# A change to a kernel

A Trainium2 kernel in raw Bass. Each change is traced through the code before it is run; then its result is given, and at the end why.

## The inputs

From the reference program:

~~~python
kernel_name = 'mk_macaron_d1_jaxref_r8_7181f5'
~~~

The reference program's inputs, by name, type and shape:

~~~text
L0_attn_x: float32 [8, 512, 128]
L0_attn_W_q: float32 [128, 128]
L0_attn_W_k: float32 [128, 128]
L0_attn_W_v: float32 [128, 128]
L0_attn_W_o: float32 [128, 128]
L0_ffn_ln1_g: float32 [128]
L0_ffn_ln1_b: float32 [128]
L0_ffn_Wqkv: float32 [128, 384]
L0_ffn_bqkv: float32 [384]
L0_ffn_Wo: float32 [128, 128]
L0_ffn_bo: float32 [128]
L0_ffn_ln2_g: float32 [128]
L0_ffn_ln2_b: float32 [128]
L0_ffn_gate_w: float32 [128, 8]
L0_ffn_W1: float32 [8, 128, 512]
L0_ffn_b1: float32 [8, 512]
L0_ffn_W2: float32 [8, 512, 128]
L0_ffn_b2: float32 [8, 128]
L0_ffn_rW1: float32 [128, 512]
L0_ffn_rb1: float32 [512]
L0_ffn_rW2: float32 [512, 128]
L0_ffn_rb2: float32 [128]
L0_ffn_coef_w: float32 [128, 2]
L0_ffn_coef_b: float32 [2]
~~~

## The kernel

This version passes the check below. Parts that the changes do not touch are left out, as marked.

~~~python
from contextlib import ExitStack
import concourse.bass as bass
# ... lines 3 to 8 stand in the diff
P = 128
BATCH, SEQ, D = 8, 512, 128
HEADS, DH = 16, 8
TOKENS = BATCH * SEQ
TILES = TOKENS // P
TPB = SEQ // P
EXPERTS, FFN = 8, 512
FC = FFN // P
PARTS = 3
EPS = 1e-5
SCALE = float(DH) ** -0.5
Q_SLOTS = [(0, 3), (0, 2), (0, 1)]
K_SLOTS = [0, 0, 0, 1, 1, 2]
SLOT_ROWS = DH * len(K_SLOTS)
# ... lines 23 to 28 stand in the diff
    return ap.unsqueeze(2).to_broadcast([ap.shape[0], ap.shape[1], n])
class Core:
    def __init__(self, nc, ctx, args):
        def sb(name, shape, dt=F32):
            return ctx.enter_context(nc.sbuf_tensor(name, shape, dt))
        self.nc, self.a = nc, args
        self.x_tok = sb("x_tok", [P, TILES, D])
        self.y_tok = sb("y_tok", [P, TILES, D])
        self.x_feat = sb("x_feat", [P, TOKENS])
        self.q_stack = [sb(f"q_stack{i}", [P, HEADS, SEQ], BF16) for i in range(2)]
        self.k_stack = [sb(f"k_stack{i}", [P, HEADS, SEQ], BF16) for i in range(2)]
        self.ident = sb("ident", [P, P])
        self.ones_row = sb("ones_row", [1, P])
        self.w_qkv = sb("w_qkv", [P, 3 * D])
        self.b_qk = sb("b_qk", [P, 2])
        self.b_v = sb("b_v", [1, D])
        self.w_o = sb("w_o", [P, D])
        self.b_o = sb("b_o", [1, D])
# ... lines 47 to 56 stand in the diff
        self.q_dram = dram("q_dram", [BATCH, HEADS, PARTS, DH, SEQ], BF16)
        self.k_dram = dram("k_dram", [BATCH, HEADS, PARTS, DH, SEQ], BF16)
# ... lines 59 to 64 stand in the diff
    def end_layer(self):
        self.nc.clear_and_free_semaphores(self.sems)
        self.nc.all_engine_barrier()
        self.sems = []
def setup(k):
    nc, a = k.nc, k.a
    with ExitStack() as ctx:
# ... lines 72 to 77 stand in the diff
            (k.w_qkv[:], a["w_qkv"]), (k.b_qk[:], a["b_qk"]),
            (k.b_v[:], a["b_v"]), (k.w_o[:], a["w_o"]), (k.b_o[:], a["b_o"]),
# ... lines 80 to 94 stand in the diff
            pool.wait_ge(filled, 1)
            pool.affine_select(out=k.ident[:], in_=k.ident[:], compare_op=ALU.not_equal, fill=1.0,
                               base=0, pattern=[[-1, P]], channel_multiplier=1).then_inc(filled, 1)
            pool.wait_ge(filled, 2)
# ... lines 99 to 114 stand in the diff
    TC = TILES // C
    with ExitStack() as ctx:
        def sb(n, shape):
            return ctx.enter_context(nc.sbuf_tensor(f"{name}_{n}", shape, F32))
        total, var, sd, r, t = (sb(n, [P, TILES]) for n in ("total", "var", "sd", "r", "t"))
        square = sb("square", [P, 2, TC, D])
        done, centered, squared, summed, rooted = (
            k.sem(f"{name}_{n}")
            for n in ("done", "centered", "squared", "summed", "rooted"))
        block = ctx.enter_context(nc.Block())
        @block.scalar
        def _(act):
            for c in range(C):
                act.wait_ge(centered, c + 1)
                if c >= 2:
                    act.wait_ge(summed, c - 1)
                act.activation(square[:, c % 2], dst[:, c * TC:(c + 1) * TC, :],
                               ACT.Square).then_inc(squared, 1)
            act.wait_ge(summed, C + 1)
            act.activation(sd[:], var[:], ACT.Sqrt).then_inc(rooted, 1)
        @block.vector
        def _(dve):
            n = 0
            for c in range(C):
                dve.tensor_reduce(total[:, c * TC:(c + 1) * TC], src[:, c * TC:(c + 1) * TC, :],
                                  AX.X, ALU.add).then_inc(done, 1)
            n += C
            dve.wait_ge(done, n)
            dve.tensor_scalar(total[:], total[:], -1.0 / D, None, ALU.mult).then_inc(done, 1)
            n += 1
            dve.wait_ge(done, n)
            for c in range(C):
                s = slice(c * TC, (c + 1) * TC)
                dve.tensor_tensor(dst[:, s, :], src[:, s, :], bcast_free(total[:, s], D),
                                  ALU.add).then_inc(centered, 1)
            for c in range(C):
                dve.wait_ge(squared, c + 1)
                dve.tensor_reduce(var[:, c * TC:(c + 1) * TC], square[:, c % 2], AX.X,
                                  ALU.add).then_inc(summed, 1)
            dve.wait_ge(summed, C)
            dve.tensor_scalar(var[:], var[:], 1.0 / D, EPS, ALU.mult, ALU.add).then_inc(summed, 1)
            dve.wait_ge(summed, C + 1)
            dve.wait_ge(rooted, 1)
            dve.reciprocal(r[:], sd[:]).then_inc(done, 1)
            for out, x0, x1 in ((t, r, r), (t, t, var)):
                n += 1
                dve.wait_ge(done, n)
                dve.tensor_tensor(out[:], x0[:], x1[:], ALU.mult).then_inc(done, 1)
            n += 1
            dve.wait_ge(done, n)
            dve.tensor_scalar(t[:], t[:], -0.5, 1.5, ALU.mult, ALU.add).then_inc(done, 1)
            n += 1
            dve.wait_ge(done, n)
            dve.tensor_tensor(r[:], r[:], t[:], ALU.mult).then_inc(done, 1)
# ... lines 169 to 171 left out
            for c in range(C):
                s = slice(c * TC, (c + 1) * TC)
                dve.tensor_tensor(dst[:, s, :], dst[:, s, :], bcast_free(r[:, s], D),
                                  ALU.mult).then_inc(done, 1)
            dve.wait_ge(done, n + C)
def to_features(k, src, gain, bias, name):
    nc = k.nc
    with ExitStack() as ctx:
        ps = ctx.enter_context(nc.psum_tensor(f"{name}_ps", [P, BATCH, SEQ], F32))
        turned = k.sem(f"{name}_turned")
        moved = k.sem(f"{name}_moved")
        block = ctx.enter_context(nc.Block())
        @block.tensor
        def _(pe):
            for t in range(TILES):
                last = pe.transpose(ps[:, t // TPB, (t % TPB) * P:(t % TPB + 1) * P], src[:, t, :],
                                    k.ident[:])
                if t % TPB == TPB - 1:
                    last.then_inc(turned, 1)
        @block.scalar
        def _(act):
            for b in range(0, BATCH, 2):
                act.wait_ge(turned, b + 1)
                act.activation(k.x_feat[:, b * SEQ:(b + 1) * SEQ], ps[:, b], ACT.Identity,
                               scale=gain, bias=bias).then_inc(moved, 1)
        @block.vector
        def _(dve):
            for b in range(1, BATCH, 2):
                dve.wait_ge(turned, b + 1)
                dve.tensor_scalar(k.x_feat[:, b * SEQ:(b + 1) * SEQ], ps[:, b], gain, bias,
                                  ALU.mult, ALU.add).then_inc(moved, 1)
            dve.wait_ge(moved, BATCH)
def project(k, rope, name):
    nc = k.nc
    RING = 3
    with ExitStack() as ctx:
        def sb(n, shape, dt=F32):
            return ctx.enter_context(nc.sbuf_tensor(f"{name}_{n}", shape, dt))
        def sem(n):
            return k.sem(f"{name}_{n}")
        ps = ctx.enter_context(nc.psum_tensor(f"{name}_ps", [P, RING, 2, SEQ], F32))
# ... lines 213 to 217 left out
        projected, taken, whole, first, less1, second, third = map(sem, (
# ... lines 219 to 221 left out
        if rope:
            table = sb("table", [P, 2, SEQ])
            turn = sb("turn", [P, 2, 2, SEQ])
            t_loaded, rotated = map(sem, ("t_loaded", "rotated"))
        block = ctx.enter_context(nc.Block())
        items = [(b, s) for b in range(BATCH) for s in range(2)]
        @block.sync
        def _(sp):
            if rope:
                sp.dma_start(table[:], k.a["rope"].rearrange("s p t -> p s t")).then_inc(t_loaded, 16)
                sp.wait_ge(t_loaded, 16)
            for n, (b, s) in enumerate(items):
                sp.wait_ge(third, n + 1)
                for i in range(PARTS):
                    sp.dma_start((k.q_dram, k.k_dram)[s][b, :, i],
                                 part[:, n % 2, i, :]).then_inc(stored[n % 2], 16)
                if s == 1:
                    sp.wait_ge(v_moved, b + 1)
                    sp.dma_start(k.v_dram[b], v_out[:, b % 2].rearrange("p t h w -> p (t h w)")
                                 ).then_inc(v_stored[b % 2], 16)
            for i in range(2):
                sp.wait_ge(stored[i], 16 * PARTS * BATCH)
                sp.wait_ge(v_stored[i], 16 * BATCH // 2)
        @block.tensor
        def _(pe):
            for n, (b, s) in enumerate(items):
# ... lines 248 to 257 left out
                if s == 0:
                    if b >= 2:
                        pe.wait_ge(v_moved, b - 1)
                    for t in range(TPB):
                        out = ps_v[:, b % 2, t * P:(t + 1) * P]
                        xt = x[:, t * P:(t + 1) * P]
                        if rope:
                            last = pe.matmul(out, xt, k.a_w[:, 4, :], start=True, stop=True)
# ... lines 266 to 318 left out
        def _(pool):
            for n in range(len(items)):
                if rope:
                    pool.wait_ge(rotated, n + 1)
                    pool.wait_ge(taken, n + 1)
                    if n >= 2:
                        pool.wait_ge(less1, n - 1)
                    pool.tensor_tensor(full[:, n % 2], turn[:, n % 2, 0], turn[:, n % 2, 1],
                                       ALU.add).then_inc(whole, 1)
                pool.wait_ge(second, n + 1)
                pool.tensor_tensor(part[:, n % 2, 2, :], rest[:, n % 2], part[:, n % 2, 1, :],
                                   ALU.subtract).then_inc(third, 1)
def attend(k, name):
# ... lines 332 to 336 left out
    RING = 3
    TURN = (HM + TPB, MAXES + 1)
    LOADS = len(Q_SLOTS) + len(K_SLOTS)
    with ExitStack() as ctx:
        def sb(n, shape, dt=F32):
            return ctx.enter_context(nc.sbuf_tensor(f"{name}_{n}", shape, dt))
        def pb(n, shape):
            return ctx.enter_context(nc.psum_tensor(f"{name}_{n}", shape, F32))
        def sem(n):
            return k.sem(f"{name}_{n}")
# ... lines 347 to 359 left out
        loaded = [sem("loaded0"), sem("loaded1")]
# ... lines 361 to 368 left out
        block = ctx.enter_context(nc.Block())
# ... lines 370 to 446 left out
        def _(pe):
# ... lines 448 to 471 left out
            def score_keys(r, par, w):
                b2 = r - 1
# ... lines 474 to 481 left out
                for i in range(2):
                    kt = 2 * half + i
                    last = pe.matmul(ps_k[:, w % 2, i], k.k_stack[1 - par][:, head, kt * P:(kt + 1) * P],
                                     k.q_stack[1 - par][:, head, :], start=True, stop=True)
                last.then_inc(k_scored, 1)
            def apply_v(r, par, v, i):
                b2 = r - 1
# ... lines 489 to 496 left out
                for g in range(4):
                    last = pe.matmul(
# ... lines 499 to 503 left out
            def one(r, par, pass1, pass2):
# ... lines 505 to 523 left out
        def _(dve):
            dve.memset(ps_o[:], 0.0).then_inc(o_zeroed, 1)
            def invert(count):
                dve.wait_ge(d_loaded, 16 * GROUPS * count)
                dve.reciprocal(den[:], den[:]).then_inc(d_inverted, 1)
            def one(r, par, pass1, pass2):
                for n in range(MAXES):
                    if pass1:
                        dve.wait_ge(q_scored, MAXES * r + n + 1)
                        dve.tensor_reduce(maxes[:, n:n + 1], ps_q[:, (n + (n >= TURN[0])) % RING], AX.X,
                                          ALU.max).then_inc(q_maxed, 1)
                    if guard_first(r) and n == 12:
                        invert(r - 1)
            rounds(dve, one)
            invert(BATCH)
        @block.scalar
        def _(act):
            def move_o(r, j):
                b2 = r - 1
                act.wait_ge(pv_done, 8 * b2 + 2 * j + 2)
                if j == 0 and guard_first(r):
                    act.wait_ge(o_divided, b2)
                act.copy(o_sb[:, j, :], ps_o[:]).then_inc(o_moved, 1)
            def move_max(r, half, later):
# ... lines 548 to 550 left out
                act.mul(m_row[:], ps_q[0:HM, TURN[half] % RING, 0:P], -1.0).then_inc(m_first, 1)
# ... lines 552 to 556 left out
            def one(r, par, pass1, pass2):
                for h in range(HEADS):
                    if pass2:
                        b2 = r - 1
                        for w in (2 * h, 2 * h + 1):
                            act.wait_ge(k_scored, UNITS * b2 + w + 1)
                            if w % 4 == 0 and (w >= 8 or guard_first(r)):
                                act.wait_ge(pv_done, 8 * b2 + w // 4 - 1)
# ... lines 565 to 576 left out
        def _(pool):
            def split(r, half):
                idx = 2 * r + half
                pool.wait_ge(m_moved, idx + 1)
                pool.tensor_tensor(m_rest[:], m_row[:], m_part[:, half, 0, :],
                                   ALU.subtract).then_inc(m_less, 1)
                pool.tensor_tensor(m_part[:, half, 1, :], m_row[:], m_part[:, half, 0, :],
                                   ALU.subtract).then_inc(m_second, 1)
                pool.wait_ge(m_less, idx + 1)
                pool.wait_ge(m_second, idx + 1)
                pool.tensor_tensor(m_part[:, half, 2, :], m_rest[:], m_part[:, half, 1, :],
                                   ALU.subtract).then_inc(m_split, 1)
            def divide(count):
                pool.wait_ge(n_loaded, 16 * GROUPS * count)
                pool.wait_ge(d_spread, 16 * count)
                pool.tensor_tensor(k.x_feat[:, bass.ds((count - 1) * SEQ, SEQ)], o_num[:], o_den[:],
                                   ALU.mult).then_inc(o_divided, 1)
            def one(r, par, pass1, pass2):
                if guard_first(r):
                    divide(r - 1)
                if pass1:
                    split(r, 0)
                    split(r, 1)
            rounds(pool, one)
            divide(BATCH)
            pool.wait_ge(o_divided, BATCH)
def output(k, w, bias, dst, name):
    nc = k.nc
    with ExitStack() as ctx:
        ps = ctx.enter_context(nc.psum_tensor(f"{name}_ps", [P, BATCH, SEQ], F32))
        multiplied = k.sem(f"{name}_multiplied")
        added = k.sem(f"{name}_added")
        block = ctx.enter_context(nc.Block())
        @block.tensor
        def _(pe):
            for t in range(TILES):
                out = ps[:, t // TPB, (t % TPB) * P:(t % TPB + 1) * P]
                last = pe.matmul(out, k.x_feat[:, t * P:(t + 1) * P], w, start=True, stop=bias is None)
                if bias is not None:
                    last = pe.matmul(out, k.ones_row[:], bias, start=False, stop=True)
                if t % TPB == TPB - 1:
                    last.then_inc(multiplied, 1)
        @block.vector
        def _(dve):
            for b in range(BATCH):
                d = dst[:, b * TPB:(b + 1) * TPB, :].rearrange("p t d -> p (t d)")
# ... lines 623 to 679 stand in the diff
            def link(ins):
                nonlocal n
                n += 1
# ... lines 683 to 802 stand in the diff
        stored = k.sem("stored")
        block = ctx.enter_context(nc.Block())
        @block.sync
        def _(sp):
            sp.dma_start(out.rearrange("b (t p) d -> p (b t) d", p=P), k.x_tok[:]).then_inc(stored, 16)
            sp.wait_ge(stored, 16)
def ffn_layer(k, name):
    layernorm(k, k.x_tok, k.y_tok, f"{name}_outer")
    with k.nc.sbuf_tensor(f"{name}_z", [P, TILES, D], F32) as z:
        layernorm(k, k.y_tok, z, f"{name}_ln1")
        to_features(k, z, k.ln[:, 0:1], k.ln[:, 1:2], f"{name}_t1")
    project(k, False, f"{name}_proj")
    attend(k, f"{name}_att")
    output(k, k.w_o[:], k.b_o[:], k.y_tok, f"{name}_out")
# ... lines 817 to 824 stand in the diff
        layernorm(k, k.x_tok, z, f"{name}_ln")
        to_features(k, z, 1.0, 0.0, f"{name}_t")
    project(k, True, f"{name}_proj")
    attend(k, f"{name}_att")
    output(k, k.a_w[:, 5, :], None, k.x_tok, f"{name}_out")
# ... lines 830 to 838 left out
def rope_tables():
# ... lines 840 to 844 left out
    sin = np.sin(angles).astype(np.float32).T
    cos = np.cos(angles).astype(np.float32).T
    both = np.zeros((2, HEADS, DH // 2, 2, SEQ), np.float32)
    both[0, :, :, 0] = cos
    both[0, :, :, 1] = cos
# ... lines 850 to 855 stand in the diff
    from concourse.bass_utils import run_bass_kernel_spmd
# ... lines 857 to 862 stand in the diff
        "a_w": np.stack([wq.T, swapped(wq).T, wk.T, swapped(wk).T, g["attn_W_v"].T, g["attn_W_o"].T]),
        "rope": rope_tables(),
        "ln": np.stack([g["ffn_ln1_g"], g["ffn_ln1_b"], g["ffn_ln2_g"], g["ffn_ln2_b"]], 1),
# ... lines 866 to 875 stand in the diff
    for name, a in arrays.items():
        feeds[f"in_{name}"] = np.ascontiguousarray(a)
        args[name] = nc.dram_tensor(f"in_{name}", a.shape, F32, kind="ExternalInput").ap()
    out = nc.dram_tensor("out", (BATCH, SEQ, D), F32, kind="ExternalOutput").ap()
    macaron(nc, args, out)
    r = run_bass_kernel_spmd(nc, [feeds], core_ids=[0])
    return r.results[0]["out"]
~~~

## The check

Each version is built for the chip and then run in the instruction-level simulator with its race detector on. The run must end, and the outputs must be finite and agree with the reference within bounds. A version can fail by a data race, a semaphore race, a deadlock, NaN or inf, wrong values, a read of memory that it has not written, or a refusal by the build. The simulator fills memory that was never written with NaN and refuses most reads of bytes that still belong to an earlier tile.

## Change 1, to the kernel above

~~~diff
--- before.py
+++ after.py
@@ -3,6 +3,8 @@
 from concourse import mybir
 F32 = mybir.dt.float32
 BF16 = mybir.dt.bfloat16
+I32 = mybir.dt.int32
+U32 = mybir.dt.uint32
 ALU = mybir.AluOpType
 ACT = mybir.ActivationFunctionType
 AX = mybir.AxisListType
@@ -23,6 +25,12 @@
 MAX_ROW = 96
 VW = DH + 1
 HALF = HEADS // 2
+ROWS = 256
+SLOTS = TOKENS // ROWS + EXPERTS - 1
+W2_AT = FFN
+B1_AT = W2_AT + FC * D
+B2_AT = B1_AT + FC
+PACK = B2_AT + D
 def guard_first(r):
     return not (isinstance(r, int) and r <= 1)
 def bcast_free(ap, n):
@@ -47,10 +55,14 @@
         self.ln = sb("ln", [P, 4])
         self.a_w = sb("a_w", [P, 6, D])
         self.gate_w = sb("gate_w", [P, EXPERTS + 2])
-        self.gate_b = sb("gate_b", [1, EXPERTS + 2])
-        self.b_down = sb("b_down", [EXPERTS + 1, D])
-        self.w_token = sb("w_token", [P, TILES, EXPERTS + 1])
+        self.gate_b = sb("gate_b", [P, EXPERTS + 2])
+        self.marks = sb("marks", [P, 2, P])
+        self.before_ones = sb("before_ones", [P, P], BF16)
+        self.all_ones = sb("all_ones", [P, P], BF16)
         self.rank = sb("rank", [P, EXPERTS])
+        self.up_to = sb("up_to", [P, EXPERTS, EXPERTS])
+        self.row_marks = sb("row_marks", [P, TOKENS // ROWS])
+        self.slot_marks = sb("slot_marks", [1, SLOTS])
         def dram(name, shape, dt):
             return nc.dram_tensor(name, shape, dt).ap()
         self.sems = []
@@ -59,6 +71,8 @@
         self.v_dram = dram("v_dram", [BATCH, P, TPB * HEADS * VW], F32)
         self.o_dram = dram("o_dram", [P, TPB * SEQ], F32)
         self.d_dram = dram("d_dram", [HEADS, SEQ], F32)
+        self.sorted_dram = dram("sorted_dram", [SLOTS * ROWS, D], F32)
+        self.done_dram = dram("done_dram", [SLOTS * ROWS, D], F32)
     def sem(self, name):
         self.sems.append(self.nc.alloc_semaphore(name))
         return self.sems[-1]
@@ -72,6 +86,8 @@
         loaded = k.sem("loaded")
         zeroed = k.sem("zeroed")
         filled = k.sem("filled")
+        rows_zeroed = k.sem("rows_zeroed")
+        zero = ctx.enter_context(nc.sbuf_tensor("zero", [P, ROWS], F32))
         block = ctx.enter_context(nc.Block())
         loads = [
             (k.x_tok[:], a["x"].rearrange("b (t p) d -> p (b t) d", p=P)),
@@ -80,15 +96,19 @@
             (k.ln[:], a["ln"]),
             (k.a_w[:], a["a_w"].rearrange("w i o -> i w o")),
             (k.gate_w[:, 0:EXPERTS], a["gate_w"]), (k.gate_w[:, EXPERTS:], a["coef_w"]),
-            (k.b_down[0:EXPERTS, :], a["b2"]), (k.b_down[EXPERTS:, :], a["rb2"]),
+            (k.gate_b[:], a["gate_b"]), (k.marks[:], a["ones"]), (k.rank[:], a["rank"]),
+            (k.up_to[:], a["up_to"]), (k.row_marks[:], a["row_marks"]),
+            (k.slot_marks[:], a["slot_marks"]),
         ]
         @block.sync
         def _(sp):
             for dst, src in loads:
                 sp.dma_start(dst, src).then_inc(loaded, 16)
-            sp.wait_ge(zeroed, 3)
-            sp.dma_start(k.gate_b[:, EXPERTS:], a["coef_b"]).then_inc(loaded, 16)
-            sp.wait_ge(loaded, 16 * (len(loads) + 1))
+            sp.wait_ge(zeroed, 2)
+            sp.dma_start(k.sorted_dram.rearrange("(a p r) d -> p a (r d)", p=P, r=2),
+                         zero[:].unsqueeze(1).to_broadcast([P, SLOTS, ROWS])).then_inc(rows_zeroed, 16)
+            sp.wait_ge(loaded, 16 * len(loads))
+            sp.wait_ge(rows_zeroed, 16)
         @block.gpsimd
         def _(pool):
             pool.memset(k.ident[:], 0.0).then_inc(filled, 1)
@@ -99,16 +119,16 @@
         @block.vector
         def _(dve):
             dve.memset(k.ones_row[:], 1.0).then_inc(zeroed, 1)
-            for e in range(EXPERTS):
-                last = dve.memset(k.rank[:, e:e + 1], float(EXPERTS - e))
-            last.then_inc(zeroed, 1)
-            dve.memset(k.gate_b[:], 0.0).then_inc(zeroed, 1)
+            dve.memset(zero[:], 0.0).then_inc(zeroed, 1)
             for t in (*k.q_stack, *k.k_stack):
                 dve.memset(t[:], 0.0).then_inc(zeroed, 1)
-            dve.wait_ge(zeroed, 7)
+            dve.wait_ge(zeroed, 6)
             for t in k.k_stack:
                 dve.memset(t[MAX_ROW:MAX_ROW + PARTS, :, :], 1.0).then_inc(zeroed, 1)
-            dve.wait_ge(zeroed, 9)
+            dve.wait_ge(loaded, 16 * len(loads))
+            dve.tensor_copy(k.before_ones[:], k.marks[:, 0]).then_inc(zeroed, 1)
+            dve.tensor_copy(k.all_ones[:], k.marks[:, 1]).then_inc(zeroed, 1)
+            dve.wait_ge(zeroed, 10)
 def layernorm(k, src, dst, name):
     nc = k.nc
     C = 4
@@ -623,57 +643,223 @@
                 dve.wait_ge(multiplied, b + 1)
                 dve.tensor_tensor(d, d, ps[:, b], ALU.add).then_inc(added, 1)
             dve.wait_ge(added, BATCH)
-def gate(k, name):
+def mixture(k, z, name):
     nc = k.nc
     E = EXPERTS
+    R = ROWS // P
+    W_RING = 4
+    STEP = 4
     with ExitStack() as ctx:
         def sb(n, shape, dt=F32):
             return ctx.enter_context(nc.sbuf_tensor(f"{name}_{n}", shape, dt))
         def sem(n):
             return k.sem(f"{name}_{n}")
-        ps = ctx.enter_context(nc.psum_tensor(f"{name}_ps", [P, TILES, E + 2], F32))
-        ps_t = ctx.enter_context(nc.psum_tensor(f"{name}_pst", [P, 2, SEQ], F32))
-        ps_b = ctx.enter_context(nc.psum_tensor(f"{name}_psb", [P, 4, SEQ], F32))
+        ps_l = ctx.enter_context(nc.psum_tensor(f"{name}_psl", [P, 2, SEQ], F32))
+        ps_h = ctx.enter_context(nc.psum_tensor(f"{name}_psh", [P, FC, SEQ], F32))
+        ps_y = ctx.enter_context(nc.psum_tensor(f"{name}_psy", [P, 2, SEQ], F32))
         logit = sb("logit", [P, TILES, E + 2])
         prob = sb("prob", [P, TILES, E + 2])
         pick = sb("pick", [P, TILES, E])
+        pick16 = sb("pick16", [P, TILES, E], BF16)
         best = sb("best", [P, 2, TILES])
         total = sb("total", [P, 2, TILES])
-        w_row = sb("w_row", [E + 1, 2, SEQ])
-        logits, exped, weighed, turned, w_moved, biased, added, step = map(sem, (
-            "logits", "exped", "weighed", "turned", "w_moved", "biased", "added", "step"))
+        scan = [sb(f"scan{i}", [P, TILES, E]) for i in range(2)]
+        n_tiles = sb("n_tiles", [P, E])
+        ends = sb("ends", [P, E])
+        over = sb("over", [P, E, TOKENS // ROWS])
+        upto = sb("upto", [P, E, E])
+        n_past = sb("n_past", [1, SLOTS])
+        past = sb("past", [1, SLOTS, E])
+        tile_expert = sb("tile_expert", [1, SLOTS], I32)
+        position = sb("position", [P, TILES], U32)
+        w_best = sb("w_best", [P, TILES])
+        w_res = sb("w_res", [P, TILES])
+        res_bias = sb("res_bias", [P, TILES // 2, D])
+        res = sb("res", [P, PACK])
+        weights = sb("weights", [P, W_RING, PACK])
+        rows_in = sb("rows_in", [P, W_RING, R, D])
+        feat = sb("feat", [P, 2, ROWS])
+        hidden = sb("hidden", [P, 2, FC, SEQ])
+        rows_out = sb("rows_out", [P, W_RING, R, D])
+        gathered = z
+        res_loaded, logits, exped, picked, counted, routed, scattered, res_ready, step = map(sem, (
+            "res_loaded", "logits", "exped", "picked", "counted", "routed", "scattered", "res_ready",
+            "step"))
+        r_bias, r_based, r_up, r_gelu, r_down, r_added = map(sem, (
+            "r_bias", "r_based", "r_up", "r_gelu", "r_down", "r_added"))
+        turned, moved, up, gelu, down, out_moved, summed, halved = map(sem, (
+            "turned", "moved", "up", "gelu", "down", "out_moved", "summed", "halved"))
+        in_loaded, out_stored = ([sem(f"{n}{i}") for i in range(W_RING)]
+                                 for n in ("in_loaded", "out_stored"))
+        fetched = [sem(f"fetched{b}") for b in range(BATCH)]
         block = ctx.enter_context(nc.Block())
         SOFT = [(0, slice(0, E)), (1, slice(E, E + 2))]
+        def w1_of(pack, c):
+            return pack[:, c * P:(c + 1) * P]
+        def w2_of(pack, c):
+            return pack[:, W2_AT + c * D:W2_AT + (c + 1) * D]
+        def b1_of(pack, c):
+            return pack[:, B1_AT + c:B1_AT + c + 1]
+        def over_slots(eng, one, first):
+            turns = SLOTS // STEP
+            for n in range(first, STEP):
+                one(n, n)
+            with eng.Fori(1, turns) as i:
+                for j in range(STEP):
+                    one(STEP * i + j, j)
+            for n in range(turns * STEP, SLOTS):
+                one(n, n % STEP)
+        def over_batches(eng, one, between=None):
+            one(0, 0)
+            if between:
+                between()
+            one(1, 1)
+            with eng.Fori(1, BATCH // 2) as i:
+                one(2 * i, 0)
+                one(2 * i + 1, 1)
+        @block.sync
+        def _(sp):
+            sp.dma_start(res[:], k.a["mlp"][E]).then_inc(res_loaded, 16)
+            def fetch_weights(n, s):
+                e = sp.value_load(tile_expert[0:1, bass.ds(n, 1)], min_val=0, max_val=E - 1)
+                sp.dma_start(weights[:, s, :], k.a["mlp"][bass.ds(e, 1)].rearrange("e p f -> (e p) f")
+                             ).then_inc(in_loaded[s], 16)
+            def fetch_rows(n, s):
+                sp.dma_start(rows_in[:, s], k.sorted_dram[bass.ds(n * ROWS, ROWS), :].rearrange(
+                    "(p r) d -> p r d", r=R)).then_inc(in_loaded[s], 16)
+            def save_rows(n, s):
+                sp.dma_start(k.done_dram[bass.ds(n * ROWS, ROWS), :].rearrange(
+                    "(p r) d -> p r d", r=R), rows_out[:, s]).then_inc(out_stored[s], 16)
+            sp.wait_ge(routed, 2)
+            for n in range(W_RING - 1):
+                fetch_weights(n, n)
+            sp.wait_ge(scattered, 16 * TILES)
+            for n in range(W_RING - 1):
+                fetch_rows(n, n)
+            def one(n, s):
+                before = (s - 1) % W_RING
+                if not isinstance(n, int) or n >= 1:
+                    sp.wait_ge(down, n)
+                if not isinstance(n, int) or n + W_RING - 1 < SLOTS:
+                    fetch_weights(n + W_RING - 1, before)
+                    fetch_rows(n + W_RING - 1, before)
+                if not isinstance(n, int) or n >= 1:
+                    sp.wait_ge(out_moved, n)
+                    save_rows(n - 1, before)
+            over_slots(sp, one, 0)
+            sp.wait_ge(out_moved, SLOTS)
+            save_rows(SLOTS - 1, (SLOTS - 1) % W_RING)
         @block.tensor
         def _(pe):
             for t in range(TILES):
-                pe.matmul(ps[:, t, :], k.x_feat[:, t * P:(t + 1) * P], k.gate_w[:], start=True, stop=False)
-                last = pe.matmul(ps[:, t, :], k.ones_row[:], k.gate_b[:], start=False, stop=True)
+                last = pe.matmul(ps_l[:, 0, t * (E + 2):(t + 1) * (E + 2)], k.x_feat[:, t * P:(t + 1) * P],
+                                 k.gate_w[:], start=True, stop=True)
             last.then_inc(logits, 1)
-            pe.wait_ge(weighed, 1)
-            for b in range(BATCH):
-                if b >= 2:
-                    pe.wait_ge(w_moved, b - 1)
+            def res_up(b):
+                for c in range(FC):
+                    if not isinstance(b, int) or b >= 1:
+                        pe.wait_ge(r_gelu, FC * b - FC + c + 1)
+                    pe.matmul(ps_h[:, c], w1_of(res, c), k.x_feat[:, bass.ds(b * SEQ, SEQ)],
+                              start=True, stop=True).then_inc(r_up, 1)
+            def res_down(b, par):
+                pe.wait_ge(r_gelu, FC * b + FC)
+                if not isinstance(b, int) or b >= 2:
+                    pe.wait_ge(r_added, TPB * b - TPB)
                 for t in range(TPB):
-                    last = pe.transpose(ps_t[0:E + 1, b % 2, t * P:(t + 1) * P],
-                                        k.w_token[:, b * TPB + t, :], k.ident[:])
+                    for c in range(FC):
+                        last = pe.matmul(ps_y[:, par, t * P:(t + 1) * P], hidden[:, par, c, t * P:(t + 1) * P],
+                                         w2_of(res, c), start=(c == 0), stop=(c == FC - 1))
+                last.then_inc(r_down, 1)
+            def count():
+                pe.wait_ge(picked, 1)
+                every = pick16[:].rearrange("p t e -> p (t e)")
+                pe.matmul(ps_l[:, 1, 0:TILES * E], k.before_ones[:], every, start=True, stop=True)
+                pe.matmul(ps_l[:, 1, TILES * E:], k.all_ones[:], every, start=True,
+                          stop=True).then_inc(counted, 1)
+            pe.wait_ge(res_loaded, 16)
+            res_up(0)
+            res_up(1)
+            res_down(0, 0)
+            count()
+            res_up(2)
+            res_down(1, 1)
+            with pe.Fori(1, BATCH // 2 - 1) as i:
+                res_up(2 * i + 1)
+                res_down(2 * i, 0)
+                res_up(2 * i + 2)
+                res_down(2 * i + 1, 1)
+            res_up(BATCH - 1)
+            res_down(BATCH - 2, 0)
+            res_down(BATCH - 1, 1)
+            def turn(n, s):
+                pe.wait_ge(in_loaded[s], 32 * ((n - s) // STEP + 1) if isinstance(n, int)
+                           else 32 * n_turn(n, s) + 32)
+                if not isinstance(n, int) or n >= 2:
+                    pe.wait_ge(moved, n - 1)
+                for r in range(R):
+                    last = pe.transpose(ps_l[:, s % 2, r * P:(r + 1) * P], rows_in[:, s, r, :], k.ident[:])
                 last.then_inc(turned, 1)
-                pe.wait_ge(w_moved, b + 1)
-                if b >= 4:
-                    pe.wait_ge(added, b - 3)
-                for t in range(TPB):
-                    last = pe.matmul(ps_b[:, b % 4, t * P:(t + 1) * P], w_row[:, b % 2, t * P:(t + 1) * P],
-                                     k.b_down[:], start=True, stop=True)
-                last.then_inc(biased, 1)
+            def go_up(n, s):
+                pe.wait_ge(moved, n + 1)
+                for c in range(FC):
+                    if isinstance(n, int) and n < 2:
+                        pe.wait_ge(r_gelu, FC * BATCH)
+                    elif c % 2 == 0:
+                        pe.wait_ge(gelu, FC * n - 2 * FC + c + 2)
+                    at = FC * (s % 2) + c
+                    last = pe.matmul(ps_h[:, at // 2, at % 2 * ROWS:(at % 2 + 1) * ROWS],
+                                     w1_of(weights[:, s], c), feat[:, s % 2, :], start=True, stop=True)
+                    if c % 2 == 1:
+                        last.then_inc(up, 1)
+            def go_down(n, s):
+                pe.wait_ge(gelu, FC * n + FC)
+                if isinstance(n, int) and n < 2:
+                    pe.wait_ge(r_added, TPB * BATCH)
+                else:
+                    pe.wait_ge(out_moved, n - 1)
+                for r in range(R):
+                    for c in range(FC):
+                        last = pe.matmul(ps_y[:, s % 2, r * P:(r + 1) * P],
+                                         hidden[:, s % 2, c, r * P:(r + 1) * P],
+                                         w2_of(weights[:, s], c), start=(c == 0), stop=(c == FC - 1))
+                last.then_inc(down, 1)
+            def n_turn(n, s):
+                return (n - s) // STEP
+            def one(n, s):
+                if not isinstance(n, int) or n + 1 < SLOTS:
+                    turn(n + 1, (s + 1) % STEP)
+                go_up(n, s)
+                if not isinstance(n, int) or n >= 1:
+                    go_down(n - 1, (s - 1) % STEP)
+            pe.wait_ge(routed, 3)
+            turn(0, 0)
+            over_slots(pe, one, 0)
+            go_down(SLOTS - 1, (SLOTS - 1) % STEP)
         @block.scalar
         def _(act):
             act.wait_ge(step, 5)
             act.activation(prob[:], logit[:], ACT.Exp).then_inc(exped, 1)
-            for b in range(BATCH):
-                act.wait_ge(turned, b + 1)
-                if b >= 2:
-                    act.wait_ge(biased, b - 1)
-                act.copy(w_row[:, b % 2, :], ps_t[0:E + 1, b % 2, :]).then_inc(w_moved, 1)
+            act.wait_ge(res_loaded, 16)
+            def res_one(b, par):
+                if not isinstance(b, int) or b >= 2:
+                    act.wait_ge(r_down, b - 1)
+                for c in range(FC):
+                    act.wait_ge(r_up, FC * b + c + 1)
+                    act.activation(hidden[:, par, c, :], ps_h[:, c], ACT.Gelu,
+                                   bias=b1_of(res, c)).then_inc(r_gelu, 1)
+            over_batches(act, res_one)
+            act.wait_ge(r_down, BATCH)
+            def one(n, s):
+                if not isinstance(n, int) or n >= 2:
+                    act.wait_ge(down, n - 1)
+                for c in range(FC):
+                    at = FC * (s % 2) + c
+                    if c % 2 == 0:
+                        act.wait_ge(up, FC // 2 * n + c // 2 + 1)
+                    act.activation(hidden[:, s % 2, c, 0:ROWS],
+                                   ps_h[:, at // 2, at % 2 * ROWS:(at % 2 + 1) * ROWS], ACT.Gelu,
+                                   bias=b1_of(weights[:, s], c)).then_inc(gelu, 1)
+            over_slots(act, one, 0)
         @block.vector
         def _(dve):
             n = 0
@@ -683,120 +869,129 @@
                 ins.then_inc(step, 1)
                 dve.wait_ge(step, n)
             dve.wait_ge(logits, 1)
-            link(dve.tensor_copy(logit[:], ps[:]))
             for i, s in SOFT:
-                link(dve.tensor_reduce(best[:, i], logit[:, :, s], AX.X, ALU.max))
-                link(dve.tensor_tensor(logit[:, :, s], logit[:, :, s],
-                                       bcast_free(best[:, i], s.stop - s.start), ALU.subtract))
+                bias = k.gate_b[:, s].unsqueeze(1).to_broadcast([P, TILES, s.stop - s.start])
+                here = ps_l[:, 0, 0:TILES * (E + 2)].rearrange("p (t e) -> p t e", e=E + 2)[:, :, s]
+                if i == 1:
+                    link(dve.tensor_tensor(logit[:, :, s], here, bias, ALU.add))
+                    here = logit[:, :, s]
+                link(dve.tensor_reduce(best[:, i], here, AX.X, ALU.max))
+                dve.tensor_tensor(logit[:, :, s], here, bcast_free(best[:, i], s.stop - s.start),
+                                  ALU.subtract).then_inc(step, 1)
+                n += 1
             dve.wait_ge(exped, 1)
             for i, s in SOFT:
                 link(dve.tensor_reduce(total[:, i], prob[:, :, s], AX.X, ALU.add))
             link(dve.reciprocal(total[:], total[:]))
-            link(dve.tensor_tensor(prob[:, :, E:], prob[:, :, E:], bcast_free(total[:, 1], 2), ALU.mult))
+            dve.tensor_tensor(w_res[:], prob[:, :, E + 1], total[:, 1], ALU.mult).then_inc(res_ready, 1)
+            link(dve.tensor_tensor(best[:, 1], total[:, 0], total[:, 1], ALU.mult))
+            link(dve.tensor_tensor(w_best[:], best[:, 1], prob[:, :, E], ALU.mult))
             rank = k.rank[:].unsqueeze(1).to_broadcast([P, TILES, E])
             link(dve.tensor_scalar(pick[:], prob[:, :, 0:E], 1.0, None, ALU.is_ge))
             link(dve.tensor_tensor(pick[:], pick[:], rank, ALU.mult))
             link(dve.tensor_reduce(best[:, 0], pick[:], AX.X, ALU.max))
             link(dve.tensor_tensor(pick[:], pick[:], bcast_free(best[:, 0], E), ALU.is_equal))
-            link(dve.tensor_tensor(total[:, 0], total[:, 0], prob[:, :, E], ALU.mult))
-            link(dve.tensor_tensor(k.w_token[:, :, 0:E], pick[:], bcast_free(total[:, 0], E), ALU.mult))
-            link(dve.tensor_copy(k.w_token[:, :, E], prob[:, :, E + 1]))
-            dve.sem_inc(weighed, 1)
+            link(dve.tensor_copy(pick16[:], pick[:]))
+            dve.sem_inc(picked, 1)
+            dve.wait_ge(counted, 1)
+            link(dve.tensor_copy(scan[0][:].rearrange("p t e -> p (t e)"), ps_l[:, 1, TILES * E:]))
+            src, dst, shift = scan[0], scan[1], 1
+            while shift < TILES:
+                dve.tensor_copy(dst[:, 0:shift, :], src[:, 0:shift, :]).then_inc(step, 1)
+                n += 1
+                link(dve.tensor_tensor(dst[:, shift:, :], src[:, shift:, :], src[:, 0:TILES - shift, :],
+                                       ALU.add))
+                src, dst, shift = dst, src, 2 * shift
+            every = src[:, TILES - 1, :]
+            link(dve.tensor_tensor(over[:], bcast_free(every, TOKENS // ROWS),
+                                   k.row_marks[:].unsqueeze(1).to_broadcast([P, E, TOKENS // ROWS]),
+                                   ALU.is_gt))
+            link(dve.tensor_reduce(n_tiles[:], over[:], AX.X, ALU.add))
+            link(dve.tensor_tensor(upto[:], n_tiles[:].unsqueeze(1).to_broadcast([P, E, E]), k.up_to[:],
+                                   ALU.mult))
+            link(dve.tensor_reduce(ends[:], upto[:], AX.X, ALU.add))
+            link(dve.tensor_tensor(past[:], ends[0:1, :].unsqueeze(1).to_broadcast([1, SLOTS, E]),
+                                   bcast_free(k.slot_marks[:], E), ALU.is_le))
+            link(dve.tensor_reduce(n_past[:], past[:], AX.X, ALU.add))
+            dve.tensor_scalar(tile_expert[:], n_past[:], float(E - 1), None, ALU.min).then_inc(routed, 1)
+            link(dve.tensor_tensor(ends[:], ends[:], n_tiles[:], ALU.subtract))
+            link(dve.tensor_scalar(ends[:], ends[:], float(ROWS), None, ALU.mult))
+            link(dve.tensor_tensor(dst[:], src[:], ends[:].unsqueeze(1).to_broadcast([P, TILES, E]), ALU.add))
+            link(dve.tensor_tensor(dst[:], dst[:], ps_l[:, 1, TILES * E:].rearrange(
+                "p (t e) -> p t e", e=E), ALU.subtract))
+            link(dve.tensor_tensor(dst[:], dst[:], ps_l[:, 1, 0:TILES * E].rearrange(
+                "p (t e) -> p t e", e=E), ALU.add))
+            link(dve.tensor_tensor(dst[:], dst[:], pick[:], ALU.mult))
+            link(dve.tensor_reduce(best[:, 0], dst[:], AX.X, ALU.add))
+            link(dve.tensor_copy(position[:], best[:, 0]))
+            dve.sem_inc(routed, 2)
+            dve.wait_ge(r_based, 2)
+            def add_res(b, par):
+                dve.wait_ge(r_down, b + 1)
+                for t in range(TPB):
+                    y = k.y_tok[:, bass.ds(b * TPB + t, 1), :].rearrange("p t d -> p (t d)")
+                    dve.scalar_tensor_tensor(out=y, in0=ps_y[:, par, t * P:(t + 1) * P],
+                                             scalar=w_res[:, bass.ds(b * TPB + t, 1)], in1=y,
+                                             op0=ALU.mult, op1=ALU.add).then_inc(r_added, 1)
+            over_batches(dve, add_res)
+            def move_feat(n, s):
+                dve.wait_ge(turned, n + 1)
+                if not isinstance(n, int) or n >= 2:
+                    dve.wait_ge(up, FC // 2 * (n - 1))
+                dve.tensor_scalar(feat[:, s % 2, :], ps_l[:, s % 2, 0:ROWS], k.ln[:, 2:3], k.ln[:, 3:4],
+                                  ALU.mult, ALU.add).then_inc(moved, 1)
+            def move_out(n, s):
+                dve.wait_ge(down, n + 1)
+                if not isinstance(n, int) or n >= W_RING:
+                    dve.wait_ge(out_stored[s], 16 * ((n - s) // STEP))
+                b2 = weights[:, s, B2_AT:].unsqueeze(1).to_broadcast([P, R, D])
+                dve.tensor_tensor(rows_out[:, s], ps_y[:, s % 2, 0:ROWS].rearrange("p (r d) -> p r d", r=R),
+                                  b2, ALU.add).then_inc(out_moved, 1)
+            def one(n, s):
+                if not isinstance(n, int) or n + 1 < SLOTS:
+                    move_feat(n + 1, (s + 1) % STEP)
+                if not isinstance(n, int) or n >= 1:
+                    move_out(n - 1, (s - 1) % STEP)
+            move_feat(0, 0)
+            over_slots(dve, one, 0)
+            move_out(SLOTS - 1, (SLOTS - 1) % STEP)
+            dve.wait_ge(r_added, TPB * BATCH)
             for b in range(BATCH):
-                d = k.y_tok[:, b * TPB:(b + 1) * TPB, :].rearrange("p t d -> p (t d)")
-                dve.wait_ge(biased, b + 1)
-                dve.tensor_tensor(d, d, ps_b[:, b % 4], ALU.add).then_inc(added, 1)
-            dve.wait_ge(added, BATCH)
-def experts(k, name):
-    nc = k.nc
-    E = EXPERTS + 1
-    RING = 3
-    with ExitStack() as ctx:
-        def sb(n, shape, dt=F32):
-            return ctx.enter_context(nc.sbuf_tensor(f"{name}_{n}", shape, dt))
-        def sem(n):
-            return k.sem(f"{name}_{n}")
-        w1 = sb("w1", [P, E, FFN])
-        w2 = sb("w2", [P, E, FC, D])
-        b1 = sb("b1", [P, E, FC])
-        hidden = sb("hidden", [P, RING, FC, SEQ])
-        ps_h = ctx.enter_context(nc.psum_tensor(f"{name}_psh", [P, 4, SEQ], F32))
-        ps_y = ctx.enter_context(nc.psum_tensor(f"{name}_psy", [P, RING, SEQ], F32))
-        w_loaded = [sem(f"w_loaded{e}") for e in range(E)]
-        b_loaded, up, gelu, down, summed, halved = map(sem, (
-            "b_loaded", "up", "gelu", "down", "summed", "halved"))
-        block = ctx.enter_context(nc.Block())
-        @block.sync
-        def _(sp):
-            sp.dma_start(b1[:], k.a["b1"]).then_inc(b_loaded, 16)
-            for e in range(E):
-                one, two = (k.a["w1"][e], k.a["w2"][e]) if e < E - 1 else (k.a["rw1"], k.a["rw2"])
-                sp.dma_start(w1[:, e, :], one).then_inc(w_loaded[e], 16)
-                sp.dma_start(w2[:, e], two.rearrange("(c p) d -> p c d", p=P)).then_inc(w_loaded[e], 16)
-            for s in w_loaded:
-                sp.wait_ge(s, 32)
-        @block.tensor
-        def _(pe):
-            def go_up(b, e, later):
-                if e < E:
-                    pe.wait_ge(w_loaded[e], 32)
-                for c in range(FC):
-                    n = e * FC + c
-                    if n >= 4 or later:
-                        pe.wait_ge(gelu, E * FC * b + n - 3)
-                    pe.matmul(ps_h[:, c], w1[:, e, c * P:(c + 1) * P],
-                              k.x_feat[:, bass.ds(b * SEQ, SEQ)], start=True, stop=True).then_inc(up, 1)
-            def go_down(b, e, later):
-                pe.wait_ge(gelu, E * FC * b + FC * (e + 1))
-                if e >= RING or later:
-                    pe.wait_ge(summed, (E * b + e - RING + 1) * TPB)
-                for t in range(TPB):
-                    for c in range(FC):
-                        last = pe.matmul(ps_y[:, e % RING, t * P:(t + 1) * P],
-                                         hidden[:, e % RING, c, t * P:(t + 1) * P],
-                                         w2[:, e, c, :], start=(c == 0), stop=(c == FC - 1))
-                last.then_inc(down, 1)
-            def one(b, later):
-                go_up(b, 0, later)
-                for e in range(E):
-                    if e + 1 < E:
-                        go_up(b, e + 1, later)
-                    go_down(b, e, later)
-            one(0, False)
-            with pe.Fori(1, BATCH) as b:
-                one(b, True)
-        @block.scalar
-        def _(act):
-            act.wait_ge(b_loaded, 16)
-            def one(b, later):
-                for e in range(E):
-                    if e >= RING or later:
-                        act.wait_ge(down, E * b + e - RING + 1)
-                    for c in range(FC):
-                        act.wait_ge(up, E * FC * b + e * FC + c + 1)
-                        act.activation(hidden[:, e % RING, c, :], ps_h[:, c], ACT.Gelu,
-                                       bias=b1[:, e, c:c + 1]).then_inc(gelu, 1)
-            one(0, False)
-            with act.Fori(1, BATCH) as b:
-                one(b, True)
-        @block.vector
-        def _(dve):
-            with dve.Fori(0, BATCH) as b:
-                for e in range(E):
-                    dve.wait_ge(down, E * b + e + 1)
-                    if e > 0:
-                        dve.wait_ge(summed, (E * b + e) * TPB)
-                    for t in range(TPB):
-                        y = k.y_tok[:, bass.ds(b * TPB + t, 1), :].rearrange("p t d -> p (t d)")
-                        w = k.w_token[:, bass.ds(b * TPB + t, 1), e]
-                        dve.scalar_tensor_tensor(out=y, in0=ps_y[:, e % RING, t * P:(t + 1) * P], scalar=w,
-                                                 in1=y, op0=ALU.mult, op1=ALU.add).then_inc(summed, 1)
-                dve.wait_ge(summed, (E * b + E) * TPB)
-                y = k.y_tok[:, bass.ds(b * TPB, TPB), :]
-                x = k.x_tok[:, bass.ds(b * TPB, TPB), :]
-                dve.scalar_tensor_tensor(out=x, in0=y, scalar=0.5, in1=x, op0=ALU.mult,
-                                         op1=ALU.add).then_inc(halved, 1)
+                dve.wait_ge(fetched[b], 16 * TPB)
+                for t in range(b * TPB, (b + 1) * TPB):
+                    dve.scalar_tensor_tensor(out=k.y_tok[:, t, :], in0=gathered[:, t, :],
+                                             scalar=w_best[:, t:t + 1], in1=k.y_tok[:, t, :],
+                                             op0=ALU.mult, op1=ALU.add).then_inc(summed, 1)
+                s = slice(b * TPB, (b + 1) * TPB)
+                dve.wait_ge(summed, TPB * (b + 1))
+                dve.scalar_tensor_tensor(out=k.x_tok[:, s, :], in0=k.y_tok[:, s, :], scalar=0.5,
+                                         in1=k.x_tok[:, s, :], op0=ALU.mult, op1=ALU.add
+                                         ).then_inc(halved, 1)
             dve.wait_ge(halved, BATCH)
+        @block.gpsimd
+        def _(pool):
+            pool.wait_ge(res_loaded, 16)
+            pool.wait_ge(res_ready, 1)
+            for i in range(2):
+                s = slice(i * TILES // 2, (i + 1) * TILES // 2)
+                if i:
+                    pool.wait_ge(r_based, i)
+                pool.tensor_tensor(res_bias[:], res[:, B2_AT:].unsqueeze(1).to_broadcast([P, TILES // 2, D]),
+                                   bcast_free(w_res[:, s], D), ALU.mult).then_inc(r_bias, 1)
+                pool.wait_ge(r_bias, i + 1)
+                pool.tensor_tensor(k.y_tok[:, s, :], k.y_tok[:, s, :], res_bias[:],
+                                   ALU.add).then_inc(r_based, 1)
+            pool.wait_ge(routed, 3)
+            for t in range(TILES):
+                pool.indirect_dma_start(k.sorted_dram, bass.IndirectOffsetOnAxis(position[:, t:t + 1], 0),
+                                        z[:, t, :], None).then_inc(scattered, 16)
+            pool.wait_ge(scattered, 16 * TILES)
+            for s in range(W_RING):
+                pool.wait_ge(out_stored[s], 16 * len(range(s, SLOTS, W_RING)))
+            for t in range(TILES):
+                pool.indirect_dma_start(gathered[:, t, :], None, k.done_dram,
+                                        bass.IndirectOffsetOnAxis(position[:, t:t + 1], 0)
+                                        ).then_inc(fetched[t // TPB], 16)
 def store(k, out):
     nc = k.nc
     with ExitStack() as ctx:
@@ -817,8 +1012,7 @@
     with k.nc.sbuf_tensor(f"{name}_z2", [P, TILES, D], F32) as z:
         layernorm(k, k.y_tok, z, f"{name}_ln2")
         to_features(k, z, k.ln[:, 2:3], k.ln[:, 3:4], f"{name}_t2")
-    gate(k, f"{name}_gate")
-    experts(k, f"{name}_moe")
+        mixture(k, z, f"{name}_moe")
     k.end_layer()
 def attention_layer(k, name):
     with k.nc.sbuf_tensor(f"{name}_z", [P, TILES, D], F32) as z:
@@ -850,6 +1044,16 @@
     both[1, :, :, 0] = -sin
     both[1, :, :, 1] = sin
     return both.reshape(2, P, SEQ)
+def marks():
+    import numpy as np
+    f = np.float32
+    return {
+        "ones": np.stack([np.triu(np.ones((P, P), f), 1), np.ones((P, P), f)], 1),
+        "rank": np.tile(np.arange(EXPERTS, 0, -1, dtype=f), (P, 1)),
+        "up_to": np.tile(np.tril(np.ones((EXPERTS, EXPERTS), f)), (P, 1, 1)),
+        "row_marks": np.tile(np.arange(0, TOKENS, ROWS, dtype=f), (P, 1)),
+        "slot_marks": np.arange(SLOTS, dtype=f).reshape(1, SLOTS),
+    }
 def kernel(**inputs):
     import numpy as np
     import concourse.bacc as bacc
@@ -857,6 +1061,9 @@
     g = {n[len("L0_"):]: np.asarray(a) for n, a in inputs.items()}
     def swapped(w):
         return w.reshape(D // 2, 2, D)[:, ::-1].reshape(D, D)
+    def packed(w1, b1, w2, b2):
+        return np.concatenate([w1, w2.reshape(FC, P, D).transpose(1, 0, 2).reshape(P, FC * D),
+                               b1.reshape(FC, P).T, np.tile(b2, (P, 1))], 1)
     wq, wk = g["attn_W_q"], g["attn_W_k"]
     arrays = {
         "x": g["attn_x"],
@@ -866,10 +1073,12 @@
         "w_qkv": g["ffn_Wqkv"], "b_qk": g["ffn_bqkv"][:2 * D].reshape(2, D).T,
         "b_v": g["ffn_bqkv"][2 * D:].reshape(1, D),
         "w_o": g["ffn_Wo"], "b_o": g["ffn_bo"].reshape(1, D),
-        "gate_w": g["ffn_gate_w"], "coef_w": g["ffn_coef_w"], "coef_b": g["ffn_coef_b"].reshape(1, 2),
-        "w1": g["ffn_W1"], "b1": np.stack([*g["ffn_b1"], g["ffn_rb1"]]).reshape(EXPERTS + 1, FC, P).transpose(2, 0, 1), "w2": g["ffn_W2"], "b2": g["ffn_b2"],
-        "rw1": g["ffn_rW1"], "rw2": g["ffn_rW2"],
-        "rb2": g["ffn_rb2"].reshape(1, D),
+        "gate_w": g["ffn_gate_w"], "coef_w": g["ffn_coef_w"],
+        "gate_b": np.tile(np.concatenate([np.zeros(EXPERTS, np.float32), g["ffn_coef_b"]]), (P, 1)),
+        "mlp": np.stack([packed(w1, b1, w2, b2) for w1, b1, w2, b2 in zip(
+            [*g["ffn_W1"], g["ffn_rW1"]], [*g["ffn_b1"], g["ffn_rb1"]],
+            [*g["ffn_W2"], g["ffn_rW2"]], [*g["ffn_b2"], g["ffn_rb2"]])]),
+        **marks(),
     }
     nc = bacc.Bacc("TRN2", target_bir_lowering=False, num_devices=1)
     feeds, args = {}, {}
~~~

### Trace

1. The diff, hunk by hunk.
   - Constants: ROWS=256, SLOTS=16+8-1=23, PACK=512+512+4+128=1156, with B2_AT=1028.
   - Core: `gate_b` reshaped; `marks`, `before_ones`, `all_ones`, `up_to`, `row_marks`, `slot_marks`, `sorted_dram` and `done_dram` are new.
   - setup: new loads, a zero fill of `sorted_dram`, semaphore `rows_zeroed`, new `zeroed` counts.
   - `gate` and `experts` give way to `mixture`: PSUM `ps_l`, `ps_h`, `ps_y`; rings `weights`, `rows_in`, `rows_out` of four slots; routing, sorting, expert loop, gather.
   - `ffn_layer` calls it inside the scope of `z`. Host side: `marks()`, `packed`, new arrays.

2. setup. DVE increments `zeroed` for ones_row (1), zero (2), four stacks (6), two k_stack rows (8), two copies (10). The waits are 6 and 10, and SP waits 2 before it reads `zero`. The copies from `k.marks` follow `wait_ge(loaded, 16 * len(loads))`, the full total. The fill reads [P, 23, 256] against 23*128*2 rows of 128, so the shapes match. `gate_b` now arrives by load, and its removed memset takes no needed wait with it. Closed.

3. Space. Printed Core tensors: the five large groups 114688 bytes, the rest 9252, together 123940. `z` adds 16384. In mixture the small tensors take 8792, and res_bias 8192, res 4624, weights 18496, rows_in 4096, feat 2048, hidden 16384 and rows_out 4096 add 57936. The sum is 207052 against the about 208 KiB that the Trainium skill's page "SBUF — State Buffer" gives as usable on trn2: it fits, with about 5,700 bytes left. PSUM is 2+4+2 = 8 banks, exactly full.

4. Routing on DVE. Does ScalarE's `act.wait_ge(step, 5)` cover both softmax groups? i=0 gives steps 1 and 2; i=1 gives 3, 4 and 5, so yes. The scan's unlinked copy and linked add write disjoint parts of `dst`, and the link waits for a count that includes the copy. `w_res` is written with `res_ready`; Pool waits for that, and DVE's later read follows `r_based` 2, which Pool raises after reading it. `tile_expert` raises `routed` to 1 and `sem_inc(routed, 2)` to 3. SP waits 2, which on the in-order DVE queue is reached only after the linked steps behind `tile_expert`. Closed.

5. Residual loop. `res_up(b)` waits `r_gelu` 4b-4+c+1, so each ps_h bank is free. `res_down` waits `r_added` 4(b-1), so batches up to b-2 have left the ps_y bank. ScalarE waits `r_down` b-1 before it rewrites hidden[par]. The logits read (bank 0) finishes before the transposes, which wait `routed` 3; the counts in bank 1 are read before that as well. Closed.

6. Expert loop counts. `over_slots` runs 0..3 in the open, Fori 1..4 gives 4..19, then 20, 21, 22. The SP lookahead at n=19 fetches 22, and at n=20 it is skipped (23 is not below 23). `in_loaded[s]` rises by 32 per use, and PE waits 32*((n-s)/4+1): at n=4, 64. `out_stored[s]` at n=4 is waited for at 16. PE's `go_down` at n=2 waits `out_moved` 1, freeing ps_y bank 0. `go_up` at n=2, c=0 waits `gelu` 2, freeing that half-pair's bank. No cycle appears: turn(n+1) needs the fetch made at SP's step n-2, which needs only `down` n-2.

7. Ring reuse of `weights`. SP's `one(n, s)` does `sp.wait_ge(down, n)`, then `fetch_weights(n + W_RING - 1, before)` with before=(s-1)%4, and only afterwards `sp.wait_ge(out_moved, n)`. The question is who still reads slot `before` when `down` reaches n.
   - PE's w1 and w2 reads for item n-1 end with the matmul that raises `down` to n.
   - ScalarE's b1 reads end before that, since go_down waits `gelu`.
   - rows_in is read by PE's transposes, earlier still.
   - DVE's `move_out(n-1)` waits `down` n, then reads `b2 = weights[:, s, B2_AT:]`, the last 128 columns of the same slot, and raises `out_moved`.

8. First trips. n=0: before=3, fetch of item 3 into the fresh slot 3. n=1: SP waits `down` 1, then issues the DMA of item 4 into weights[:, 0, 0:1156]. DVE's `move_out(0, 0)` is released by the same `down` 1 and reads weights[:, 0, 1028:1156]. Could another line order them? The DMA's other prerequisite is the `value_load` of `tile_expert`, which says nothing about DVE. SP's `out_moved` 1 wait stands behind both fetches. DVE's `out_stored` wait applies to rows_out and points the other way. Program order on SP and on DVE does not cross engines; the Trainium skill's "Architecture — The Big Picture" says engines run in parallel and synchronize only through semaphores. Nothing orders the read against the write.

9. Middle and last. At n=10, item 13 goes into slot 1 after `down` 10, while `move_out(9)` reads slot 1 after `down` 10. At n=19, item 22 goes into slot 2, beside `move_out(18)`. The same open pair occurs at each n from 1 to 19.

10. Remaining places. rows_out slot reuse is held by `out_stored`; SP saves after `out_moved`. Pool's scatter reads `z` after `routed` 3, and the gather overwrites `z` after `scattered` 512 and all `out_stored`. Every done_dram slot is stored, so the gather reads written rows. The final DVE sums wait per-batch `fetched` at 64 and `summed`. These close.

11. Weighing. Build limits, counts and waits hold in the printed lines. The b2 read of `weights` against the refill of that slot is unordered on every schedule, first met at n=1. The forecast is a data race in SBUF between SP's weight DMA and DVE's `move_out`.

Verdict before the run: it fails with a data race (chance of passing: 5 in 100).

### Result

The version failed with a data race.

~~~text
RaceCondition: Single-core race (core 0)
WRITE(f0_moe_weights) without proper synchronization with prior op READ(f0_moe_weights) which is DVE instruction #711, but this WRITE is only synchronized with DVE instructions through #709. The current op is SDMA packets on HWDGE queue of SP (qSPDynamicHW) engines 0,1,2,3,4,5,6,7,8,9,10,11,12,13,14,15 (#370 on engine 0).
Prior Instruction I-6899 : DVE TensorTensor wait:S[f0_moe_down]>=1 out=[dt.float32@f0_moe_rows_out_set:[[1024, 128], [1, 256]]] in=[dt.float32@f0_moe_psy_set:[[1024, 128], [1, 256]], dt.float32@f0_moe_weights_set+1028:[[4624, 128], [0, 2], [1, 128]]] op=AluOpType.add  update:S[f0_moe_out_moved]++1
Current Instruction I-5740 :  SP DMACopy out=[dt.float32@f0_moe_weights_set:[[4624, 128], [1, 1156]], R64[SP_bcreg0_lo:SP_bcreg0_hi]] in=[dt.float32@in_mlp_set:R[SP_tmp_5738][[1156, 128], [1, 1156]], R64[SP_bcreg0_lo:SP_bcreg0_hi]] queue=qSPDynamicHW mode=Copy oob_is_err=True cce_op=AluOpType.bypass single_packet=False ant_dge_precooked=True  update:S[f0_moe_in_loaded0]+=16
~~~

## Trying a fix

Steps 7 and 8 found it: DVE #711 is `move_out(0, 0)`, reading slot 0 at offset 1028 and raising `f0_moe_out_moved`; I-5740 is SP's refill, ordered only through #709. The refill must wait for `out_moved` n, which implies `down` n; changing its one guard suffices.

~~~diff
--- before.py
+++ after.py
@@ -740,5 +740,5 @@
                 before = (s - 1) % W_RING
                 if not isinstance(n, int) or n >= 1:
-                    sp.wait_ge(down, n)
+                    sp.wait_ge(out_moved, n)
                 if not isinstance(n, int) or n + W_RING - 1 < SLOTS:
                     fetch_weights(n + W_RING - 1, before)
~~~

Reaching `out_moved` n means `move_out(n-1)` has finished reading, and its own `down` wait carries the PE and ScalarE readers. The new risk is a cycle: DVE first does `move_feat(n+1)`, whose item SP fetched at step n-2, or in the prologue, so none closes. Its `out_stored` wait needs the save made at n-4. Counts and space stay unchanged. A fault hidden in the gather or in values remains possible. Chance of passing: 88 in 100.

The patched version passed the check.

The run confirms that the one replaced wait clears the race and closes no cycle; the patched version was not run on a chip. It cures the fault. It gives up the overlap of `move_out(n - 1)` with both fetches, although `fetch_rows` needs no more than `down` n. Keeping that wait and moving `fetch_weights` behind the later `sp.wait_ge(out_moved, n)` would spare the rows; that order was not run. In the patched version that later wait is now redundant.

## Why change 1 failed

A refill must be ordered after the slot's last reader. The rule comes from the code and the message. Before the change no weight slot was refilled during the expert loop: each call of `experts` loaded `w1`, `w2` and `b1` for every expert once, and the second biases lay in `b_down`.

A chip could be harmed: the Trainium skill says engines synchronize only through semaphores, so a late DVE could add another expert's bias. This is not run, and how often DVE would lose is unknown.

The trace in hindsight. Steps 7 and 8 decided it, by listing the readers of slot `before` and finding that DVE's `b2` read outlives `down`. The message prints the pair that step 8 names.

The recount agrees: 23 slots, PACK 1156, 207052 bytes with about 5,700 left, `in_loaded` 64 and `out_stored` 16 at n=4, and open pairs for n from 1 to 19. At n=10 and n=19 the slots are 1 and 2, as step 9 says.

One clause of step 6 is too strong: SP's step n-2 needs not only `down` n-2, because SP runs in order and has first passed step n-3's `sp.wait_ge(out_moved, n)`, which is `out_moved` n-3. That wait closes no cycle either, so the step's conclusion stands.

The deciding lines are all printed. The patched version shows that the accesses closed in steps 2 to 6 and 10 do not fail this check. No second fault showed.

To carry over. When a ring slot packs several operands into one buffer, list every engine that reads any part of it, and check that the refill is ordered after each of them has finished. A semaphore that only releases a reader does not show that it has finished.
